# Earlier load and quantisation of the first FFN weight tile, with the weight staging slots swapped and the LayerNorm/transpose tail reordered

A Trainium2 kernel in raw Bass, reviewed for correctness before it was run.

## The reference

~~~python
import numpy as np
import jax
import jax.numpy as jnp
def _softmax(x, axis=-1):
    return jax.nn.softmax(x, axis=axis)
def _gelu(x):
    return jax.nn.gelu(x, approximate=True)
def _silu(x):
    return jax.nn.silu(x)
def _sigmoid(x):
    return jax.nn.sigmoid(x)
def _layernorm(x, axis=-1, eps=1e-05):
    m = jnp.mean(x, axis=axis, keepdims=True)
    v = jnp.var(x, axis=axis, keepdims=True)
    return (x - m) / jnp.sqrt(v + eps)
def _scatter_add(tgt, idx, src, axis=0):
    return tgt.at[idx].add(src)
def _segment_sum(src, seg, n):
    return jax.ops.segment_sum(src, seg, n)
kernel_name = 'mk_flamingo_gated_d1_seqx_r2_3d3e7c'
def setup_inputs(seed: int=0):
    np.random.seed(seed)
    _w = jnp.asarray
    def _rec_inputs():
        import jax
        import jax.numpy as jnp
        _rk = jax.random.key(seed)
        x = -0.0003929 + 0.9999 * jax.random.normal(jax.random.fold_in(_rk, 1), (8, 224, 1024), jnp.float32)
        _lenS = 224 - jax.random.randint(jax.random.fold_in(_rk, 7), (8,), 0, max(1, 224 // 4) + 1, jnp.int32)
        _lenS2 = 750 - jax.random.randint(jax.random.fold_in(_rk, 8), (8,), 0, max(1, 750 // 4) + 1, jnp.int32)
        _ctx_2048P = jax.random.normal(jax.random.fold_in(_rk, 11), (8, 16, 1024), jnp.float32)
        _ctx_2048c = jax.random.dirichlet(jax.random.fold_in(_rk, 511), 0.3 * jnp.ones((16,), jnp.float32), (8, 750))
        _ctx_2048t = jnp.einsum('bsk,bkd->bsd', _ctx_2048c, _ctx_2048P)
        _ctx_2048t = _ctx_2048t * jax.lax.rsqrt(jnp.mean(jnp.square(_ctx_2048t)) + 1e-12) * 0.953939
        ctx_2048 = -0.000514642 + 1.00011 * (_ctx_2048t + 0.3 * jax.random.normal(jax.random.fold_in(_rk, 611), (8, 750, 1024), jnp.float32))
        _g = jax.random.normal(jax.random.fold_in(_rk, 9001), (2, 1), jnp.float32)
        _g = jnp.sign(_g) * jnp.maximum(jnp.abs(_g), 1.0) + (_g == 0) * 1.0
        g_xattn = _g[0]
        g_ffn = _g[1]
        return (x, ctx_2048, g_xattn, g_ffn)
    x, ctx_2048, g_xattn, g_ffn = _rec_inputs()
    def _L0_xattn_setup():
        import jax, jax.numpy as jnp
        import numpy as np
        DIM = 1024
        NHEADS = 32
        HEAD_DIM = DIM // NHEADS
        EPS = 1e-06
        def _rmsnorm(t):
            return t * jax.lax.rsqrt(jnp.mean(t * t, axis=-1, keepdims=True) + EPS)
        key = jax.random.key(seed)
        kx, kc, kq, kk, kv = jax.random.split(key, 5)
        x = jax.random.normal(kx, (2, 2048, DIM), dtype=jnp.float32)
        context = jax.random.normal(kc, (2, 256, DIM), dtype=jnp.float32)
        std = 0.02
        Wq = jax.random.normal(kq, (DIM, DIM), dtype=jnp.float32) * std
        Wk = jax.random.normal(kk, (DIM, DIM), dtype=jnp.float32) * std
        Wv = jax.random.normal(kv, (DIM, DIM), dtype=jnp.float32) * std
        return {'x': x, 'context': context, 'Wq': Wq, 'Wk': Wk, 'Wv': Wv}
    _L0_xattn_all = _L0_xattn_setup()
    _L0_xattn_in = {k: v for k, v in _L0_xattn_all.items() if k in ('Wq', 'Wk', 'Wv')}
    del _L0_xattn_all
    def _L0_ffn_setup():
        import jax, jax.numpy as jnp
        import numpy as np
        EPS = 1e-08
        def _quantize(w):
            gamma = jnp.mean(jnp.abs(w))
            return jnp.clip(jnp.round(w / (gamma + EPS)), -1.0, 1.0)
        def _bitlinear(x, w):
            return jnp.matmul(x, _quantize(w).T)
        key = jax.random.key(seed)
        k1, k2, k3, k4 = jax.random.split(key, 4)
        d, h = (1024, 2816)
        x = jax.random.normal(k1, (4, 1024, d), dtype=jnp.float32)
        w1 = jax.random.normal(k2, (h, d), dtype=jnp.float32)
        w2 = jax.random.normal(k3, (h, d), dtype=jnp.float32)
        w3 = jax.random.normal(k4, (d, h), dtype=jnp.float32)
        return {'x': x, 'w1': w1, 'w2': w2, 'w3': w3}
    _L0_ffn_all = _L0_ffn_setup()
    _L0_ffn_in = {k: v for k, v in _L0_ffn_all.items() if k in ('w1', 'w2', 'w3')}
    del _L0_ffn_all
    return {'x': x, 'ctx_2048': ctx_2048, 'g_xattn': g_xattn, 'g_ffn': g_ffn, 'L0_xattn_Wq': _L0_xattn_in['Wq'], 'L0_xattn_Wk': _L0_xattn_in['Wk'], 'L0_xattn_Wv': _L0_xattn_in['Wv'], 'L0_ffn_w1': _L0_ffn_in['w1'], 'L0_ffn_w2': _L0_ffn_in['w2'], 'L0_ffn_w3': _L0_ffn_in['w3']}
def reference(x, ctx_2048, g_xattn, g_ffn, L0_xattn_Wq, L0_xattn_Wk, L0_xattn_Wv, L0_ffn_w1, L0_ffn_w2, L0_ffn_w3):
    import jax
    import jax.numpy as jnp
    def _L0_xattn_ref(x, context, Wq, Wk, Wv):
        import jax, jax.numpy as jnp
        import numpy as np
        DIM = 1024
        NHEADS = 32
        HEAD_DIM = DIM // NHEADS
        EPS = 1e-06
        def _rmsnorm(t):
            return t * jax.lax.rsqrt(jnp.mean(t * t, axis=-1, keepdims=True) + EPS)
        b, n, _ = x.shape
        m = context.shape[1]
        q = x @ Wq.T
        k_raw = context @ Wk.T
        v_raw = context @ Wv.T
        q = q.reshape(b, n, NHEADS, HEAD_DIM).transpose(0, 2, 1, 3)
        kv = jnp.concatenate([k_raw, v_raw], axis=-1)
        kv = kv.reshape(b, m, NHEADS, HEAD_DIM, 2)
        k = kv[..., 0].transpose(0, 2, 1, 3)
        v = kv[..., 1].transpose(0, 2, 1, 3)
        q = _rmsnorm(q)
        k = _rmsnorm(k)
        scale = HEAD_DIM ** (-0.5)
        scores = jnp.einsum('bhnd,bhmd->bhnm', q, k) * scale
        attn = jax.nn.softmax(scores, axis=-1)
        out = jnp.einsum('bhnm,bhmd->bhnd', attn, v)
        return out.transpose(0, 2, 1, 3).reshape(b, n, NHEADS * HEAD_DIM)
    def _L0_ffn_ref(x, w1, w2, w3):
        import jax, jax.numpy as jnp
        import numpy as np
        EPS = 1e-08
        def _quantize(w):
            gamma = jnp.mean(jnp.abs(w))
            return jnp.clip(jnp.round(w / (gamma + EPS)), -1.0, 1.0)
        def _bitlinear(x, w):
            return jnp.matmul(x, _quantize(w).T)
        x1 = _bitlinear(x, w1)
        x2 = _bitlinear(x, w2)
        hidden = jax.nn.sigmoid(x1) * x2
        return _bitlinear(hidden, w3)
    x = x + jnp.tanh(g_xattn[0]) * _L0_xattn_ref(_layernorm(x, axis=-1), ctx_2048, L0_xattn_Wq, L0_xattn_Wk, L0_xattn_Wv)
    x = x + jnp.tanh(g_ffn[0]) * _L0_ffn_ref(_layernorm(x, axis=-1), L0_ffn_w1, L0_ffn_w2, L0_ffn_w3)
    return x
_drawn_inputs = setup_inputs
def setup_inputs(seed=0):
    import zlib
    import numpy as np
    out = dict(_drawn_inputs(seed))
    spreads = {}
    factors = {}
    for name, (base, spread) in spreads.items():
        noise = np.random.default_rng([zlib.crc32(name.encode()), seed]).standard_normal(out[name].shape)
        drawn = base * np.exp(spread * noise) if base else spread * noise
        out[name] = jnp.asarray(drawn.astype(out[name].dtype))
    for name, factor in factors.items():
        out[name] = (out[name] * factor).astype(out[name].dtype)
    return out
~~~

## The kernel before

This version passed the check below.

Parts that the change does not touch are left out, as marked.

~~~python
from contextlib import ExitStack
import concourse.bass as bass
from concourse import mybir
ALU = mybir.AluOpType
ACT = mybir.ActivationFunctionType
AX_X = mybir.AxisListType.X
F32 = mybir.dt.float32
F32R = mybir.dt.float32r
F16 = mybir.dt.float16
BF16 = mybir.dt.bfloat16
P = 128
B, S, D = 8, 224, 1024
SK = 750
NH, DH = 32, 32
F = 2816
KC = D // P
TOK = B * S
NT = TOK // P
KT, KW = 6, 125
G, HG = 4, 8
GC = HG * DH
U = G * B
NQ = 4 * KT
VW = 3 * DH + 1
SHIFT = 5
LAG = 3
LNLAG = 3
QROWS = (P, S - P)
LT = 112
NL = TOK // LT
FJ = F // P
CH = ((0, 512), (512, 512), (1024, 512), (1536, 256))
MP = 2 * P
NM = TOK // MP
WPAIRS = 3 * FJ // 2
LN_EPS, RMS_EPS, Q_EPS = 1e-5, 1e-6, 1e-8
SCALE = float(DH) ** -0.5
ROOT = float(DH) ** 0.5
# ... lines 39 to 42 left out
def flamingo_kernel(nc, x_d, ctx_d, wq_d, wkv_d, wffn_d, gates_d, out_d):
    qst_d = nc.dram_tensor("q_stacks", [G, P, HG, TOK], F16, kind="Internal").ap()
    att_d = nc.dram_tensor("attention", [U, S, GC], F32, kind="Internal").ap()
    cn_d = nc.dram_tensor("x1_normalised", [TOK, 2, D], F16, kind="Internal").ap()
    x1_d = nc.dram_tensor("x_after_attention", [TOK, D], F32, kind="Internal").ap()
    hid_d = nc.dram_tensor("hidden", [P, FJ, 2, TOK], F16, kind="Internal").ap()
    top = ExitStack()
    def sem(name):
        return top.enter_context(nc.semaphore(name))
    def sb(scope, name, shape, dt):
        return scope.enter_context(nc.sbuf_tensor(name, shape, dt))
    with top:
# ... lines 55 to 74 left out
        ps = top.enter_context(nc.psum_tensor("ps", [P, 8, 512], F32))
# ... lines 76 to 173 left out
        att_saved = [sem(f"att_saved{i}") for i in range(2)]
        gsum_ready = sem("gsum_ready"); gmat_ready = sem("gmat_ready")
        gall_ready = sem("gall_ready"); thr_step = sem("thr_step")
        lx_in = [sem(f"lx_in{i}") for i in range(4)]
        x1_ready = sem("x1_ready"); ln_saved = [sem(f"ln_saved{i}") for i in range(4)]
        stage_in = [sem(f"stage_in{i}") for i in range(4)]
        lmv_ready = sem("lmv_ready"); lve_ready = sem("lve_ready")
        lrs_ready = sem("lrs_ready"); cn_ready = sem("cn_ready"); cnh_ready = sem("cnh_ready")
        cnl_ready = sem("cnl_ready"); cnT_ready = sem("cnT_ready")
        xnTh_ready = sem("xnTh_ready"); xnTl_ready = sem("xnTl_ready")
        w_in = [sem(f"w_in{i}") for i in range(2)]
        wneg_ready = sem("wneg_ready"); wquant_ready = sem("wquant_ready")
        h_ready = sem("h_ready"); sg_ready = sem("sg_ready"); hf_ready = sem("hf_ready")
        hh_ready = sem("hh_ready"); hl_ready = sem("hl_ready")
        hid_saved = [sem(f"hid_saved{i}") for i in range(2)]
# ... lines 189 to 192 left out
        def tiles_of_x(eng, step):
# ... lines 194 to 198 left out
            for i in (NT - 2, NT - 1):
                step(i, i % 2, i)
        def units(eng, unit, group=None):
            if group:
                group(0)
# ... lines 204 to 216 left out
            for b in range(B):
                unit((G - 1) * B + b, b % 2, 2, b, G - 1, b >= LNLAG)
            unit(U, 0, U, None, None, False)
            unit(U + 1, 1, U + 1, None, None, False)
        def projects(k):
            return k < U
# ... lines 223 to 225 left out
            if k == 0:
                return t >= n
            return k < U or (k == U and t < n)
        LN_FIRST = {10: 2, 11: 4, 12: 7, 13: 8}
        LN_SLOT = {10: 2, 11: 3, 12: 1, 13: 0, 14: 2, 15: 3}
        def ln_tiles(u, k, t, ln, stage):
            after = {"add": 0, "stats": 1, "norm": 2, "low": 2 if ln else 3}[stage]
            if ln:
                i = 2 * (u - (G - 1) * B - LNLAG)
                return [i + h for h in range(2) if t - 3 * h == after]
            return [i for i, n in LN_FIRST.items() if k >= U and n == (k - U) * KT + t - after]
        def ln_slot(i):
            return LN_SLOT.get(i, 0)
        def ln_uses(i):
            return sum(ln_slot(n) == ln_slot(i) for n in range(i))
        X_TRANSPOSED = ((0, 1, 2, 3, 4, 5, 6), (7, 8), (9, 10), (11, 12), (13,), (14, 15), (), ())
        X_OUT = (range(0, 9), range(9, 13), range(13, 16), ())
        def phase_a_over(eng):
            eng.wait_ge(qTa_ready, 2 * NT)
            eng.wait_ge(qTb_ready, 2 * NT)
            for c in range(2):
                eng.wait_ge(q_saved[c], 32 * NT)
        def phase_b_over(eng):
            eng.wait_ge(pv_done, NQ * U)
            eng.wait_ge(o_ready, 8 * U)
            eng.wait_ge(gall_ready, 1)
        block = top.enter_context(nc.Block())
        @block.sync
        def _(sp):
            sp.dma_start(gates[:, :], gates_d).then_inc(gates_in, 16)
            for i in range(2):
                sp.dma_start(xraw[:, i, :], x_d[i, :, :]).then_inc(x_in[i], 16)
# ... lines 258 to 268 left out
            def step_a(i, par, last):
                if not last:
                    sp.wait_ge(xn_ready, i + 1)
                    sp.dma_start(xraw[:, par, :], x_d[i + 2, :, :]).then_inc(x_in[par], 16)
                if not (isinstance(i, int) and i == 0):
                    save_q(2 * i - 2, i - 1, 0)
                    save_q(2 * i - 1, i - 1, 1)
            tiles_of_x(sp, step_a)
            for c in range(2):
                save_q(2 * NT - 2 + c, NT - 1, c)
                sp.wait_ge(q_saved[c], 32 * NT)
            def load_ctx(T, slot, idx):
                wait(sp, clo_ready, T - 2)
                sp.dma_start(craw[:, slot, :, :], ctx_d[idx, :, :, :]).then_inc(ctx_in[slot], 16)
            def save_att(a, par, qts=(0, 1)):
                sp.wait_ge(att_ready, 2 * a + 1 + qts[-1])
                for qt in qts:
                    n = QROWS[qt]
                    sp.dma_start(att_d[a, qt * P:qt * P + n, :],
                                 oatt[0:n, par, qt, :, :].rearrange("p h d -> p (h d)")
                                 ).then_inc(att_saved[par], 16)
            def ln_load(i):
                s, b = ln_slot(i), i // 2
                if ln_slot(i) == 0:
                    sp.wait_ge(wklo_ready, KC * G)
                else:
                    sp.wait_ge(kv_ready, KT * U)
                sp.wait_ge(att_saved[b % 2], 32 * (((G - 1) * B + b) // 2 + 1) - (16 if i == NL - 2 else 0))
                wait(sp, ln_saved[s], 32 * ln_uses(i))
                cx, ca, _ = ln_mem[s]
                sp.dma_start(cx[:, :], x_d.rearrange("i p d -> (i p) d")[i * LT:i * LT + LT, :]
                             ).then_inc(lx_in[s], 16)
                for g in range(G):
                    r0 = LT * (i % 2)
                    sp.dma_start(ca[:, GC * g:GC * g + GC], att_d[g * B + b, r0:r0 + LT, :]).then_inc(lx_in[s], 16)
            def ln_save(i):
                s = ln_slot(i)
                _, ca, cn = ln_mem[s]
                sp.wait_ge(cnl_ready, i + 1)
                sp.dma_start(x1_d[i * LT:i * LT + LT, :], ca[:, :]).then_inc(ln_saved[s], 16)
                sp.dma_start(cn_d[i * LT:i * LT + LT, :, :], cn[:, :, :]).then_inc(ln_saved[s], 16)
            def unit_b(u, par, k, b, g, ln):
                if projects(k):
                    for t in range(KT):
                        load_ctx(u * KT + t, (par * KT + t) % 3, b * KT + t)
                        if t == KT - 1:
                            if k >= 2:
                                sp.wait_ge(s_ready, (u - 1) * NQ)
                            sp.dma_start(qT[:, par, :, :],
                                         qst_d[g, :, :, bass.ds(b * S, S)]).then_inc(q_in[par], 16)
                        if t == 1 and k >= 2 and not (isinstance(u, int) and u == 2):
                            save_att(u - 3, 1 - par)
                        if ln and t in (1, 4):
                            i = 2 * (b - LNLAG) + t // 4
                            if i:
                                ln_save(i - 1)
                            ln_load(i)
                        if t == 2:
                            if k >= 2:
                                sp.wait_ge(gsum_ready, u * 2 - 2)
                            sp.dma_start(gbuf[:, par, :, :], wffn_d[u, :, :, :]).then_inc(gw_in[par], 16)
                if k == U:
                    load_ctx(U * KT, 0, 0)
                    sp.wait_ge(gsum_ready, 2 * U - 2)
                    sp.dma_start(gbuf[:, 0, :, :], wffn_d[U, :, :, :]).then_inc(gw_in[0], 16)
                if k == U:
                    save_att(U - 3, 1)
                    for i in (10, 11):
                        ln_load(i)
                    ln_save(9)
                    save_att(U - 2, 0)
                    for i in (12, 13):
                        ln_load(i)
                    ln_save(10)
                    ln_save(11)
            def prefetch_w(g):
                sp.wait_ge(wklo_ready, KC * g)
                sp.dma_start(wkraw[:, :, :], wkv_d[g, :, :, :]).then_inc(wk_in, 16)
            unit_b(0, 0, 0, 0, 0, False)
            prefetch_w(1)
            for u in range(1, 4):
                unit_b(u, u % 2, min(u, 2), u, 0, False)
            with sp.Fori(2, B // 2) as pair:
                for s in range(2):
                    unit_b(pair * 2 + s, s, 2, pair * 2 + s, 0, False)
            with sp.Fori(1, G - 1) as g:
                for s in range(2):
                    unit_b(g * B + s, s, 2, s, g, False)
                prefetch_w(g + 1)
                with sp.Fori(1, B // 2) as pair:
                    for s in range(2):
                        unit_b(g * B + pair * 2 + s, s, 2, pair * 2 + s, g, False)
            for b in range(B):
                unit_b((G - 1) * B + b, b % 2, 2, b, G - 1, b >= LNLAG)
            unit_b(U, 0, U, None, None, False)
            unit_b(U + 1, 1, U + 1, None, None, False)
            phase_b_over(sp)
            def load_w(j, s):
                for m in range(3):
                    sp.dma_start(wraw[:, s, m, :], wffn_d[m * (FJ // 2) + j, :, s, :]).then_inc(w_in[s], 16)
            def load_stage(i):
                s = ln_slot(i)
                sp.wait_ge(ln_saved[s], 32 * (ln_uses(i) + 1))
                wait(sp, cnT_ready, i - 3)
                sp.dma_start(stage[:, i % 4, :, :], cn_d[i * LT:i * LT + LT, :, :]).then_inc(stage_in[i % 4], 16)
            for i in range(4):
                load_stage(i)
            load_w(0, 0)
            load_stage(4)
            for qt in range(2):
                save_att(U - 1, 1, (qt,))
                ln_load(NL - 2 + qt)
                load_stage(5 + qt)
            ln_save(12)
            ln_save(13)
            load_w(0, 1)
            for i in range(7, 13):
                load_stage(i)
            ln_save(14)
            ln_save(15)
            for i in range(13, NL):
                load_stage(i)
            def save_hid(j, s):
                for c, (c0, n) in enumerate(CH):
                    sp.wait_ge(hl_ready, j * 4 + (c + 1))
                    sp.dma_start(hid_d[:, j, :, c0:c0 + n], hh[:, c % 2, :, 0:n]).then_inc(hid_saved[c % 2], 16)
            with sp.Fori(1, FJ // 2) as pair:
                for s in range(2):
                    sp.wait_ge(wquant_ready, pair * 6 + (3 * s - 3))
                    load_w(pair, s)
                    save_hid(pair * 2 + (s - 2), s)
            for s in range(2):
                save_hid(FJ - 2 + s, s)
            for s in range(2):
                sp.wait_ge(hid_saved[s], 32 * FJ)
            def load_hid(m, par):
                sp.dma_start(hid[:, par, :, :, :], hid_d[:, :, :, bass.ds(m * MP, MP)]).then_inc(hid_in[par], 16)
# ... lines 406 to 431 left out
        def _(pool):
# ... lines 433 to 476 left out
            o_step = sem("o_step")
            def attend_out(a, par, qt):
                n = QROWS[qt]
                o = oraw[0:n, par, qt, :, :]
                done = a * 8 + 4 * qt
                if qt == 0:
                    pool.wait_ge(o_ready, a * 8 + 8)
                    wait(pool, att_saved[par], (a - par) * 16)
                wait(pool, att_ready, a * 2 + qt)
                pool.tensor_tensor(osum[0:n, :, :], o[:, :, 0:DH], o[:, :, 2 * DH:3 * DH], ALU.add
                                   ).then_inc(o_step, 1)
# ... lines 488 to 498 left out
            def ln_add(i):
                s = ln_slot(i)
                cx, ca, _ = ln_mem[s]
                pool.wait_ge(lx_in[s], 80 * (ln_uses(i) + 1))
                pool.tensor_tensor(ca[:, :], ca[:, :], cx[:, :], ALU.add).then_inc(x1_ready, 1)
            def ln_rstd(i):
# ... lines 505 to 510 left out
            def ln_low(i):
                cx, _, cn = ln_mem[ln_slot(i)]
                pool.wait_ge(cnh_ready, i + 1)
                pool.tensor_tensor(cn[:, 1, :], cx[:, :], cn[:, 0, :], ALU.subtract).then_inc(cnl_ready, 1)
            def unit_b(u, par, k, b, g, ln):
                for t in range(KT):
# ... lines 517 to 535 left out
        def _(act):
# ... lines 537 to 547 left out
            def w_high(g):
                act.wait_ge(wk_in, g * 16 + 16)
                if not isinstance(g, int):
                    act.wait_ge(kv_ready, g * (B * KT))
                for kc in range(KC):
                    act.activation(wkhi[:, kc, :], wkraw[:, kc, :], ACT.Copy).then_inc(wkhi_ready, 1)
# ... lines 554 to 585 left out
            phase_a_over(act)
            def ln_high(i):
                cx, _, cn = ln_mem[ln_slot(i)]
                act.wait_ge(cn_ready, i + 1)
# ... lines 590 to 598 left out
            def unit_b(u, par, k, b, g, ln):
                for r in range(NQ):
# ... lines 601 to 605 left out
                    def value_high():
                        wait(act, pv_done, (u - 1) * NQ - 2 if t == 1 else (u - 1) * NQ if t > 1
                             else (u - 2) * NQ)
                        act.activation(val[0:KW, vp, vt, :, DH:2 * DH],
                                       bank(pt)[0:KW, GC:2 * GC].rearrange("p (h d) -> p h d", d=DH),
# ... lines 611 to 619 left out
                    if j == 1 and projects(k):
                        tn = par * KT + t + 1
                        slot = tn % 3
                        uses = (u - par) * 32 + 16 * (tn // 3 + 1)
                        ctx_high(u * KT + (t + 1), tn % 2, slot, uses)
                    if j == 3 and behind(k, t, 1):
                        act.wait_ge(vres_ready, Tb + 1)
# ... lines 627 to 633 left out
                    if r % 6 == 2 and attends(k, r, 14):
                        w = (r - 14) // 6
                        pr, op = (w % 4), (par if w < 0 else 1 - par)
                        act.wait_ge(pv_done, (u - 1) * NQ + 6 * w + 6)
                        if w == 0:
                            wait(act, att_ready, (u - 2) * 2)
                        for qt, n in enumerate(QROWS):
                            c0 = 2 * VW * qt
                            act.activation(oraw[0:n, op, qt, 2 * pr:2 * pr + 2, :],
                                           bank(6 + pr % 2)[0:n, c0:c0 + 2 * VW].rearrange(
                                               "p (h d) -> p h d", d=VW), ACT.Copy).then_inc(o_ready, 1)
                    if attends(k, r, SHIFT + 1):
                        e = r - SHIFT - 1
                        R = (u - 1) * NQ + e
# ... lines 648 to 653 left out
                    if attends(k, r, SHIFT):
                        e = r - SHIFT
                        R = (u - 1) * NQ + e
# ... lines 657 to 661 left out
                    if j == 1 and t == 1 and behind(k, t, 1):
                        value_high()
                    if j == (1 if ln else 3):
                        for i in ln_tiles(u, k, t, ln, "norm"):
                            ln_high(i)
            units(act, unit_b, group_b)
            phase_b_over(act)
            def x_out(i):
                act.wait_ge(cnT_ready, i + 1)
                act.activation(xnTh[:, :, i * LT:i * LT + LT],
                               bank(4 + 2 * (i % 2), F16).rearrange("p (k n) -> p k n", n=P)[:, :, 0:LT],
                               ACT.Copy).then_inc(xnTh_ready, 1)
            def hidden(j, first):
                for c, (c0, n) in enumerate(CH):
                    m = j * 4 + c
                    if first:
                        for i in X_OUT[c]:
                            x_out(i)
                            if i in (7, 8):
                                ln_high(i + 7)
                    act.wait_ge(h_ready, m + 1)
                    wait(act, hf_ready, m - 1)
                    act.activation(sg[:, c % 2, 0:n], bank(c % 2)[:, 0:n], ACT.Sigmoid).then_inc(sg_ready, 1)
                    act.wait_ge(hf_ready, m + 1)
                    if not (first and c < 2):
                        act.wait_ge(hid_saved[c % 2], j * 32 + 16 * (c // 2))
                    act.activation(hh[:, c % 2, 0, 0:n], hf[:, c % 2, 0:n], ACT.Copy).then_inc(hh_ready, 1)
            hidden(0, True)
            with act.Fori(1, FJ) as j:
                hidden(j, False)
        @block.vector
        def _(dve):
            def x_norm(i, par):
                dve.wait_ge(x_in[par], (i - par) * 8 + 16)
                wait(dve, mv_ready, i)
# ... lines 697 to 701 left out
            def x_norm2(i, par):
                dve.wait_ge(xrs_ready, i + 1)
                wait(dve, xT_ready, i)
                dve.tensor_scalar(xn[:, :], xraw[:, par, :], bag[:, par, 0:1], xrs[:, par, :], ALU.subtract,
                                  ALU.mult).then_inc(xn_ready, 1)
            def x_low(i, par):
                dve.wait_ge(xhi_ready, i + 1)
                dve.tensor_tensor(xlo[:, par, :], ps[:, 0:2, :].rearrange("p b n -> p (b n)"),
                                  xhi[:, par, :].bitcast(F32), ALU.subtract).then_inc(xlo_ready, 1)
            x_norm(0, 0)
            x_norm(1, 1)
            x_norm2(0, 0)
            x_low(0, 0)
            for kc in range(KC):
                dve.wait_ge(wqhi_ready, kc + 1)
                dve.tensor_tensor(wqlo[:, kc, :], wqraw[:, kc % 4, :], wqhi[:, kc, :].bitcast(F32),
                                  ALU.subtract).then_inc(wqlo_ready, 1)
            x_norm2(1, 1)
            def half_sums(h):
# ... lines 721 to 729 left out
            def half_low(h, c):
                dve.wait_ge(qhi_ready, h + 1)
                dve.tensor_tensor(qnat[:, c, :, 1:4:2, :],
                                  qhat[:, :, :].unsqueeze(2).to_broadcast([P, 16, 2, DH]),
                                  qnat[:, c, :, 0:4:2, :], ALU.subtract).then_inc(qlo_ready, 1)
            def half_out(h, i, c):
                dve.wait_ge(qT_ready, h + 1)
                if not isinstance(i, int) or i > 0:
                    dve.wait_ge(q_saved[c], i * 32)
                dve.tensor_copy(qTs[:, c, 8:16, :], bank(5 + 2 * c, F16).rearrange("p (h n) -> p h n", n=P)
                                ).then_inc(qTb_ready, 1)
            def step_a(i, par, last):
                first = isinstance(i, int) and i == 0
                for c in range(2):
                    h = 2 * i + c
# ... lines 745 to 760 left out
            def w_low(g):
                for kc in range(KC):
                    dve.wait_ge(wkhi_ready, g * KC + (kc + 1))
                    dve.tensor_tensor(wklo[:, kc, :], wkraw[:, kc, :], wkhi[:, kc, :].bitcast(F32),
                                      ALU.subtract).then_inc(wklo_ready, 1)
            w_low(0)
            phase_a_over(dve)
            dve.memset(val[:, :, :, :, 3 * DH:VW], 1.0).then_inc(v3_ready, 1)
            def ln_stats(i):
                s = ln_slot(i)
                ca = ln_mem[s][1]
                dve.wait_ge(x1_ready, i + 1)
# ... lines 773 to 776 left out
                dve.bn_aggr(cag[:, s, :], cst[:, :, :]).then_inc(lmv_ready, 1)
            def ln_norm(i):
                s = ln_slot(i)
                cx, ca, _ = ln_mem[s]
                dve.wait_ge(lrs_ready, i + 1)
                dve.tensor_scalar(cx[:, :], ca[:, :], cag[:, s, 0:1], crs[:, s, :], ALU.subtract, ALU.mult
                                  ).then_inc(cn_ready, 1)
            def ctx_low(T, par, slot):
                dve.wait_ge(chi_ready, T + 1)
                dve.tensor_tensor(clo[:, par, :, :], craw[:, slot, :, :], chi[:, par, :, :].bitcast(F32),
                                  ALU.subtract).then_inc(clo_ready, 1)
            ctx_low(0, 0, 0)
            def group_b(g):
                if not (isinstance(g, int) and g == 0):
                    w_low(g)
            def weight_sums():
                dve.wait_ge(gsum_ready, 2 * WPAIRS)
                dve.tensor_reduce(gmat[:, :], gsum[:, :].rearrange("p (m n) -> p m n", m=3), AX_X, ALU.add
                                  ).then_inc(gmat_ready, 1)
            def thresholds():
                dve.wait_ge(gall_ready, 1)
                dve.tensor_scalar(thr[:, 0, :], bank(0)[:, 0:3], 1.0 / (F * D), Q_EPS, ALU.mult, ALU.add
                                  ).then_inc(thr_step, 1)
                dve.wait_ge(thr_step, 1)
                dve.tensor_scalar(thr[:, 1, :], thr[:, 0, :], 0.5, None, ALU.mult).then_inc(thr_step, 1)
                dve.tensor_scalar(thr[:, 2, :], thr[:, 0, :], -0.5, None, ALU.mult).then_inc(thr_step, 1)
            def unit_b(u, par, k, b, g, ln):
                for r in range(NQ):
                    t, j = r // 4, r % 4
                    Tb = u * KT + (t - 1)
                    pt = (par * KT + t - 1) % 2
                    vt = (t - 1) % KT
                    vp = par if t >= 1 else 1 - par
                    if k == U and r == 20:
                        weight_sums()
                    if k == U + 1 and r == 4:
                        thresholds()
                    if j == 0 and behind(k, t, 2):
                        dve.wait_ge(khi_ready, Tb)
                        dve.tensor_tensor(knat[0:KW, 1 - pt, :, 2:4, :],
                                          khat[0:KW, :, :].unsqueeze(2).to_broadcast([KW, HG, 2, DH]),
                                          knat[0:KW, 1 - pt, :, 0:2, :], ALU.subtract).then_inc(klo_ready, 1)
                    if j == 0 and behind(k, t, 1):
                        dve.wait_ge(ksq_ready, Tb + 1)
                        wait(dve, krs_ready, Tb)
                        dve.tensor_reduce(kss[0:KW, :], ksq[0:KW, :, :], AX_X, ALU.add).then_inc(kss_ready, 1)
                    if j == (2 if t == 1 else 1) and behind(k, t, 1):
                        dve.wait_ge(v1_ready, Tb + 1)
                        if k or t > 1:
                            dve.wait_ge(v3_ready, Tb + 1)
                        dve.tensor_tensor(vres[0:KW, :, :],
                                          bank(pt)[0:KW, GC:2 * GC].rearrange("p (h d) -> p h d", d=DH),
                                          val[0:KW, vp, vt, :, DH:2 * DH], ALU.subtract
                                          ).then_inc(vres_ready, 1)
                    if j == 1 and projects(k):
                        tn = par * KT + t + 1
                        ctx_low(u * KT + (t + 1), tn % 2, tn % 3)
                    if j == 2 and behind(k, t, 1):
                        dve.wait_ge(krs_ready, Tb + 1)
# ... lines 836 to 840 left out
                    if j == 2 and behind(k, t, 2):
                        tt = (t - 2) % KT
                        kp = par if t >= 2 else 1 - par
                        dve.wait_ge(kT_ready, Tb)
                        wait(dve, s_ready, (u - 1) * NQ if t >= 2 else (u - 2) * NQ)
                        dve.tensor_copy(kst[:, kp, :, tt * KW:tt * KW + KW],
                                        bank(2, F16).rearrange("p (h n) -> p h n", n=P)[:, :, 0:KW]
                                        ).then_inc(kst_ready, 1)
                    if j == 3 and behind(k, t, 1):
                        dve.wait_ge(v2_ready, Tb + 1)
                        dve.tensor_tensor(val[0:KW, vp, vt, :, 0:DH], vres[0:KW, :, :],
                                          val[0:KW, vp, vt, :, 2 * DH:3 * DH], ALU.subtract
                                          ).then_inc(v3_ready, 1)
                    if r in (7, 15) and k <= U:
# ... lines 855 to 857 left out
                        dve.tensor_reduce(gsum[:, bass.ds(u * 2 + a, 1)], gbuf[:, par, a, :], AX_X, ALU.add,
                                          apply_absolute_value=True).then_inc(gsum_ready, 1)
                    if attends(k, r, SHIFT + 1):
                        e = r - SHIFT - 1
                        dve.wait_ge(phi_ready, (u - 1) * NQ + e + 1)
                        dve.tensor_tensor(plo[0:KW, e % 6, :, :],
                                          pf[0:KW, e % 6, :].rearrange("p (t n) -> p t n", t=2),
                                          phi[0:KW, e % 6, :, :], ALU.subtract).then_inc(plo_ready, 1)
                    if j == (0 if ln else 2):
                        for i in ln_tiles(u, k, t, ln, "stats"):
                            ln_stats(i)
                    if j == (0 if ln else 3):
                        for i in ln_tiles(u, k, t, ln, "norm"):
                            ln_norm(i)
            units(dve, unit_b, group_b)
            dve.wait_ge(thr_step, 3)
            dve.wait_ge(tanh_ready, 1)
            phase_b_over(dve)
            def x_out(i):
                dve.wait_ge(cnT_ready, i + 1)
                dve.tensor_copy(xnTl[:, :, i * LT:i * LT + LT],
                                bank(5 + 2 * (i % 2), F16).rearrange("p (k n) -> p k n", n=P)[:, :, 0:LT]
                                ).then_inc(xnTl_ready, 1)
            def quantise(j, pair, s, ms=range(3)):
                dve.wait_ge(w_in[s], pair * 48 + 48)
                for m in ms:
                    n = j * 3 + m
                    wait(dve, wquant_ready, n)
                    dve.tensor_scalar(wneg[:, :], wraw[:, s, m, :], thr[:, 2, m:m + 1], None, ALU.is_lt
                                      ).then_inc(wneg_ready, 1)
                    dve.wait_ge(wneg_ready, n + 1)
                    if m < 2:
                        if m == 0:
                            wait(dve, h_ready, (j - 1) * 4)
                        dst = w12q[:, s, m, :, :].rearrange("p k n -> p (k n)")
                    else:
                        if isinstance(j, int) and j == 0:
                            for n in (12, 13):
                                dve.wait_ge(ln_saved[ln_slot(n)], 32 * (ln_uses(n) + 1))
                        dst = w3q[:, j, :]
                    dve.scalar_tensor_tensor(out=dst, in0=wraw[:, s, m, :], scalar=thr[:, 1, m:m + 1],
                                             in1=wneg[:, :], op0=ALU.is_gt, op1=ALU.subtract
                                             ).then_inc(wquant_ready, 1)
            def hidden(j, first):
                for c, (c0, n) in enumerate(CH):
                    m = j * 4 + c
                    if first and c:
                        for i in X_OUT[c]:
                            x_out(i)
                        quantise(1, 0, 1, (c - 1,))
                    dve.wait_ge(sg_ready, m + 1)
                    if not (first and c < 2):
                        dve.wait_ge(hl_ready, m - 1)
                    dve.tensor_tensor(hf[:, c % 2, 0:n], bank(2 + c % 2)[:, 0:n], sg[:, c % 2, 0:n], ALU.mult
                                      ).then_inc(hf_ready, 1)
                    dve.wait_ge(hh_ready, m + 1)
                    dve.tensor_tensor(hh[:, c % 2, 1, 0:n], hf[:, c % 2, 0:n], hh[:, c % 2, 0, 0:n],
                                      ALU.subtract).then_inc(hl_ready, 1)
            for i in range(5):
                x_out(i)
            quantise(0, 0, 0, (0, 1))
            for i in range(5, 8):
                x_out(i)
            ln_stats(14)
            ln_norm(14)
            x_out(8)
            ln_stats(15)
            ln_norm(15)
            quantise(0, 0, 0, (2,))
            hidden(0, True)
            with dve.Fori(1, FJ // 2) as pair:
                quantise(pair * 2, pair, 0)
                hidden(pair * 2 - 1, False)
                quantise(pair * 2 + 1, pair, 1)
                hidden(pair * 2, False)
            hidden(FJ - 1, False)
            def result(m, par, first):
                for tt in range(2):
                    dve.wait_ge(y_ready, m * 2 + tt + 1)
                    dve.wait_ge(x1_in[tt], m * 16 + 16)
                    if not first:
                        dve.wait_ge(out_saved[tt], m * 16)
                    b0 = 4 * par + 2 * tt
                    dve.scalar_tensor_tensor(out=ob[:, tt, :], in0=ps[:, b0:b0 + 2, :].rearrange("p b n -> p (b n)"),
# ... lines 942 to 948 left out
        def _(pe):
# ... lines 950 to 978 left out
            def step_a(i, par, last):
                first = isinstance(i, int) and i == 0
                for c in range(2):
                    q_half(2 * i + c, i, par, c, first and c == 0)
# ... lines 983 to 991 left out
            def unit_b(u, par, k, b, g, ln):
                for r in range(NQ):
                    t, j = r // 4, r % 4
                    T = u * KT + t
                    pt = (par * KT + t) % 2
                    if k == U + 1 and r == 0:
                        pe.wait_ge(gmat_ready, 1)
# ... lines 999 to 1014 left out
                    if attends(k, r, SHIFT):
# ... lines 1016 to 1018 left out
                        R = (u - 1) * NQ + e
                        if e in (0, 1, 2):
                            pe.wait_ge(kst_ready, (u - 1) * KT + 2 * c + 2)
                        if e == 0:
                            pe.wait_ge(q_in[ap], (u - 1 - ap) * 8 + 16)
# ... lines 1024 to 1031 left out
                    if attends(k, r, SHIFT + LAG):
# ... lines 1033 to 1035 left out
                        R = (u - 1) * NQ + e
                        sl = e % 6
                        pair = hd // 2
                        if e == 0:
                            pe.wait_ge(v3_ready, u * KT + 1)
                        if e % 6 == 0 and not (k == 1 and e < 12):
                            pe.wait_ge(o_ready, (u - 1) * 8 + 2 * (e // 6) - 2)
# ... lines 1043 to 1056 left out
                    if j == 1 and behind(k, t, 2):
                        pn = pt
                        pe.wait_ge(klo_ready, T - 1)
                        wait(pe, kst_ready, T - 2)
                        for h in range(HG):
                            mm = pe.transpose(bank(2, F16)[:, h * P:h * P + KW],
# ... lines 1063 to 1078 left out
            def hidden(j, s, first):
                if first:
                    pe.wait_ge(thr_step, 3)
                pe.wait_ge(wquant_ready, j * 3 + 2)
                for c, (c0, n) in enumerate(CH):
                    if first:
# ... lines 1085 to 1088 left out
                    for m in range(2):
# ... lines 1090 to 1094 left out
                        if first and m == 0:
                            for i in X_TRANSPOSED[2 * c + 1]:
                                xn_transpose(i)
                    mm.then_inc(h_ready, 1)
                    if first and c < 3:
                        for i in X_TRANSPOSED[2 * c + 2]:
# ... lines 1101 to 1103 left out
            with pe.Fori(1, FJ // 2) as pair:
                for s in range(2):
                    hidden(pair * 2 + s, s, False)
            pe.wait_ge(wquant_ready, 3 * FJ)
            pe.wait_ge(hf_ready, 4 * FJ)
            def result(m, par, first):
                pe.wait_ge(hid_in[par], (m - par) * 8 + 16)
# ... lines 1111 to 1127 left out
def kernel(x, ctx_2048, g_xattn, g_ffn, L0_xattn_Wq, L0_xattn_Wk, L0_xattn_Wv, L0_ffn_w1, L0_ffn_w2, L0_ffn_w3):
# ... lines 1129 to 1148 left out
    args = [nc.dram_tensor(n, a.shape, F32, kind="ExternalInput").ap() for n, a in arrays.items()]
    out = nc.dram_tensor("out", (TOK, D), F32, kind="ExternalOutput").ap()
# ... lines 1151 to 1154 left out
~~~

## The change

The change hides the start of the FFN phase under the end of attention. The first weight triple is loaded while unit U is still running, into the half of `wraw` that becomes free first, and its w1 and w2 parts are quantised inside unit U+1 right after the thresholds are known. With that work out of the tail, the transposes, evacuations and last two LayerNorm tiles are regrouped so that the first hidden chunk can start after five token tiles. Staging loads on the sync queue are interleaved to match.

~~~diff
--- before.py
+++ after.py
@@ -237,10 +237,10 @@
         def ln_slot(i):
             return LN_SLOT.get(i, 0)
         def ln_uses(i):
             return sum(ln_slot(n) == ln_slot(i) for n in range(i))
-        X_TRANSPOSED = ((0, 1, 2, 3, 4, 5, 6), (7, 8), (9, 10), (11, 12), (13,), (14, 15), (), ())
-        X_OUT = (range(0, 9), range(9, 13), range(13, 16), ())
+        X_TRANSPOSED = ((0, 1, 2, 3, 4), (5, 6, 7), (8, 9, 10), (11, 12), (13,), (14, 15), (), ())
+        X_OUT = (range(0, 11), range(11, 13), range(13, 16), ())
         def phase_a_over(eng):
             eng.wait_ge(qTa_ready, 2 * NT)
             eng.wait_ge(qTb_ready, 2 * NT)
             for c in range(2):
@@ -286,8 +286,11 @@
                     n = QROWS[qt]
                     sp.dma_start(att_d[a, qt * P:qt * P + n, :],
                                  oatt[0:n, par, qt, :, :].rearrange("p h d -> p (h d)")
                                  ).then_inc(att_saved[par], 16)
+            def load_w(j, s):
+                for m in range(3):
+                    sp.dma_start(wraw[:, 1 - s, m, :], wffn_d[m * (FJ // 2) + j, :, s, :]).then_inc(w_in[s], 16)
             def ln_load(i):
                 s, b = ln_slot(i), i // 2
                 if ln_slot(i) == 0:
                     sp.wait_ge(wklo_ready, KC * G)
@@ -338,8 +341,11 @@
                     ln_save(9)
                     save_att(U - 2, 0)
                     for i in (12, 13):
                         ln_load(i)
+                    sp.wait_ge(gsum_ready, 2 * WPAIRS)
+                    sp.wait_ge(kst_ready, KT * U)
+                    load_w(0, 0)
                     ln_save(10)
                     ln_save(11)
             def prefetch_w(g):
                 sp.wait_ge(wklo_ready, KC * g)
@@ -362,32 +368,32 @@
                 unit_b((G - 1) * B + b, b % 2, 2, b, G - 1, b >= LNLAG)
             unit_b(U, 0, U, None, None, False)
             unit_b(U + 1, 1, U + 1, None, None, False)
             phase_b_over(sp)
-            def load_w(j, s):
-                for m in range(3):
-                    sp.dma_start(wraw[:, s, m, :], wffn_d[m * (FJ // 2) + j, :, s, :]).then_inc(w_in[s], 16)
             def load_stage(i):
                 s = ln_slot(i)
                 sp.wait_ge(ln_saved[s], 32 * (ln_uses(i) + 1))
                 wait(sp, cnT_ready, i - 3)
                 sp.dma_start(stage[:, i % 4, :, :], cn_d[i * LT:i * LT + LT, :, :]).then_inc(stage_in[i % 4], 16)
             for i in range(4):
                 load_stage(i)
-            load_w(0, 0)
             load_stage(4)
-            for qt in range(2):
-                save_att(U - 1, 1, (qt,))
-                ln_load(NL - 2 + qt)
-                load_stage(5 + qt)
+            save_att(U - 1, 1, (0,))
+            ln_load(NL - 2)
+            load_stage(5)
+            load_stage(6)
+            save_att(U - 1, 1, (1,))
+            ln_load(NL - 1)
+            load_stage(7)
+            load_stage(8)
             ln_save(12)
             ln_save(13)
+            for i in range(9, 12):
+                load_stage(i)
             load_w(0, 1)
-            for i in range(7, 13):
-                load_stage(i)
             ln_save(14)
             ln_save(15)
-            for i in range(13, NL):
+            for i in range(12, NL):
                 load_stage(i)
             def save_hid(j, s):
                 for c, (c0, n) in enumerate(CH):
                     sp.wait_ge(hl_ready, j * 4 + (c + 1))
@@ -676,10 +682,10 @@
                     m = j * 4 + c
                     if first:
                         for i in X_OUT[c]:
                             x_out(i)
-                            if i in (7, 8):
-                                ln_high(i + 7)
+                            if i in (4, 7):
+                                ln_high(14 if i == 4 else 15)
                     act.wait_ge(h_ready, m + 1)
                     wait(act, hf_ready, m - 1)
                     act.activation(sg[:, c % 2, 0:n], bank(c % 2)[:, 0:n], ACT.Sigmoid).then_inc(sg_ready, 1)
                     act.wait_ge(hf_ready, m + 1)
@@ -788,8 +794,28 @@
             ctx_low(0, 0, 0)
             def group_b(g):
                 if not (isinstance(g, int) and g == 0):
                     w_low(g)
+            def quantise(j, pair, s, ms=range(3)):
+                dve.wait_ge(w_in[s], pair * 48 + 48)
+                for m in ms:
+                    n = j * 3 + m
+                    wait(dve, wquant_ready, n)
+                    dve.tensor_scalar(wneg[:, :], wraw[:, 1 - s, m, :], thr[:, 2, m:m + 1], None, ALU.is_lt
+                                      ).then_inc(wneg_ready, 1)
+                    dve.wait_ge(wneg_ready, n + 1)
+                    if m < 2:
+                        if m == 0:
+                            wait(dve, h_ready, (j - 1) * 4)
+                        dst = w12q[:, s, m, :, :].rearrange("p k n -> p (k n)")
+                    else:
+                        if isinstance(j, int) and j == 0:
+                            for n in (12, 13):
+                                dve.wait_ge(ln_saved[ln_slot(n)], 32 * (ln_uses(n) + 1))
+                        dst = w3q[:, j, :]
+                    dve.scalar_tensor_tensor(out=dst, in0=wraw[:, 1 - s, m, :], scalar=thr[:, 1, m:m + 1],
+                                             in1=wneg[:, :], op0=ALU.is_gt, op1=ALU.subtract
+                                             ).then_inc(wquant_ready, 1)
             def weight_sums():
                 dve.wait_ge(gsum_ready, 2 * WPAIRS)
                 dve.tensor_reduce(gmat[:, :], gsum[:, :].rearrange("p (m n) -> p m n", m=3), AX_X, ALU.add
                                   ).then_inc(gmat_ready, 1)
@@ -810,8 +836,10 @@
                     if k == U and r == 20:
                         weight_sums()
                     if k == U + 1 and r == 4:
                         thresholds()
+                    if k == U + 1 and r == 6:
+                        quantise(0, 0, 0, (0, 1))
                     if j == 0 and behind(k, t, 2):
                         dve.wait_ge(khi_ready, Tb)
                         dve.tensor_tensor(knat[0:KW, 1 - pt, :, 2:4, :],
                                           khat[0:KW, :, :].unsqueeze(2).to_broadcast([KW, HG, 2, DH]),
@@ -877,28 +905,8 @@
                 dve.wait_ge(cnT_ready, i + 1)
                 dve.tensor_copy(xnTl[:, :, i * LT:i * LT + LT],
                                 bank(5 + 2 * (i % 2), F16).rearrange("p (k n) -> p k n", n=P)[:, :, 0:LT]
                                 ).then_inc(xnTl_ready, 1)
-            def quantise(j, pair, s, ms=range(3)):
-                dve.wait_ge(w_in[s], pair * 48 + 48)
-                for m in ms:
-                    n = j * 3 + m
-                    wait(dve, wquant_ready, n)
-                    dve.tensor_scalar(wneg[:, :], wraw[:, s, m, :], thr[:, 2, m:m + 1], None, ALU.is_lt
-                                      ).then_inc(wneg_ready, 1)
-                    dve.wait_ge(wneg_ready, n + 1)
-                    if m < 2:
-                        if m == 0:
-                            wait(dve, h_ready, (j - 1) * 4)
-                        dst = w12q[:, s, m, :, :].rearrange("p k n -> p (k n)")
-                    else:
-                        if isinstance(j, int) and j == 0:
-                            for n in (12, 13):
-                                dve.wait_ge(ln_saved[ln_slot(n)], 32 * (ln_uses(n) + 1))
-                        dst = w3q[:, j, :]
-                    dve.scalar_tensor_tensor(out=dst, in0=wraw[:, s, m, :], scalar=thr[:, 1, m:m + 1],
-                                             in1=wneg[:, :], op0=ALU.is_gt, op1=ALU.subtract
-                                             ).then_inc(wquant_ready, 1)
             def hidden(j, first):
                 for c, (c0, n) in enumerate(CH):
                     m = j * 4 + c
                     if first and c:
@@ -914,16 +922,16 @@
                     dve.tensor_tensor(hh[:, c % 2, 1, 0:n], hf[:, c % 2, 0:n], hh[:, c % 2, 0, 0:n],
                                       ALU.subtract).then_inc(hl_ready, 1)
             for i in range(5):
                 x_out(i)
-            quantise(0, 0, 0, (0, 1))
+            ln_stats(14)
+            ln_norm(14)
             for i in range(5, 8):
                 x_out(i)
-            ln_stats(14)
-            ln_norm(14)
-            x_out(8)
             ln_stats(15)
             ln_norm(15)
+            for i in range(8, 11):
+                x_out(i)
             quantise(0, 0, 0, (2,))
             hidden(0, True)
             with dve.Fori(1, FJ // 2) as pair:
                 quantise(pair * 2, pair, 0)
~~~

## The check

The check is the build for the chip, then a run in the instruction-level simulator with its race detector on. The run must end, and the outputs must be finite and agree with the reference within bounds. The ways it can end:

A. it passes
B. a data race: two accesses to the same memory (SBUF, PSUM or DRAM) that nothing orders, a PSUM bank conflict among them
C. a semaphore race: a wait that different increments can meet, or an increment or clear that is not ordered with a wait and can change what the wait sees
D. deadlock or hang: instructions wait on each other for ever, whether the build finds the cycle, the simulator stops, or the run times out
E. NaN or inf turns up in an output or on the way
F. wrong values: finite, but they differ from the reference by more than the check allows
G. a read of memory that was never written or still holds another tile's data, or an access out of bounds
H. the build refuses the kernel: no space, an operand or instruction that the hardware rules do not allow, or a check of the builder such as low-precision accumulation
I. the chip stops the program with an error

## The review, before the run

**Thresholds against the moved quantise (least trusted).** `thresholds()` runs on the vector engine at `k == U + 1 and r == 4`. It writes `thr[:, 0]`, waits `thr_step` 1, then writes `thr[:, 1]` (count 2) and `thr[:, 2]` (count 3).

Previously every `quantise` call stood after `dve.wait_ge(thr_step, 3)`, which follows `units(dve, unit_b, group_b)`. The new call at `r == 6` stands before that wait. Its first `tensor_scalar` reads `thr[:, 2, m:m + 1]`, and the following `scalar_tensor_tensor` reads `thr[:, 1, m:m + 1]`.

The waits in front of the first read are:
- `w_in[0] >= 48`, set by DMAs that depend on `gsum_ready` and `kst_ready`, both reached in unit U before the thresholds exist;
- `wait(dve, wquant_ready, 0)`, which has nothing to wait for.

Between r=4 and r=6 the vector queue holds only the last two `plo` subtractions (e = -2 and -1), which wait on `phi_ready` from ScalarE. Nothing visible makes those increments depend on `thr_step`. `ln_norm(11)` falls at r=3, before the thresholds. LayerNorm tile 12 reaches its stats only at t=2.

So no semaphore orders the write of `thr[:, 2]` before its read. Program order on one engine is not completion. The Trainium skill's VectorE page says the DRAIN does not make a same-engine read-after-write safe, with a `[P,1]` scalar operand as its example. It adds that one intervening op cures it on silicon, so the chip may give right numbers here.

The kernel treats such pairs as needing semaphores even across intervening ops: `dve.wait_ge(gsum_ready, 2 * WPAIRS)`, `dve.wait_ge(v3_ready, Tb + 1)` before `vres`, `dve.wait_ge(hl_ready, m - 1)` before `hf`, and the `thr_step` 1 wait itself. A race detector with the same rule reports this pair.

**Overlays.** `load_w(0, 0)` now writes `wraw[:, 1]` before `phase_b_over(sp)`. It is guarded by `gsum_ready` 66 (33 units × 2), `kst_ready` 192, and `kv_ready` 192 through `ln_load`. `w12q[:, 0]` and `wneg` are now written before `phase_b_over(dve)`. The allocations are in left-out lines. A tenant still live in the attention tail would also be a race, so this stays partly open.

**Slot swap.** Load and both reads use `1 - s`, while `w_in[s]` and `w12q[:, s]` keep `s`. `load_w(pair, 0)` waits `6*pair - 3`, the count after weight tile `2*pair - 2`, the last user of that slot. Consistent.

**Deadlock.**
- The r=6 wait needs SP to pass `ln_save(9)`, `save_att(U-2)`, `gsum_ready` 66 (unit U, r=15) and `kst_ready` 192 (unit U, t=1). None needs unit U+1 vector work past r=6.
- In the tail, `load_stage(8)` needs `cnT_ready` 5, given by the first transpose group 0–4. `ln_load(14)` comes before `load_stage(5)`, so `ln_stats(14)` after `x_out(4)` can proceed.
- `load_stage(9..11)` need counts 6–8, given by group 5–7. `load_stage(12)` needs 9, given by tile 8 after chunk 0.
- ScalarE's `ln_high(14)` after tile 4 and `ln_high(15)` after tile 7 match the vector order. No cycle found.

**Chunk coverage.** Chunks end at tokens 512, 1024, 1536 and 1792, needing 5, 10, 14 and 16 tiles. The new `X_TRANSPOSED` delivers 5, 11, 14 and 16 in time. Both engines evacuate 0–10, then 11–12, then 13–15.

**Other counts.** `wquant_ready` still advances three per weight tile in order. `w3q[:, 0]` keeps its `ln_saved` waits. The rebinding of `n` there comes after its last use.

**Numerics and shapes.** Formulas, dtypes and extents are unchanged. The moved functions are defined before use.

Chances: A 0.16, B 0.74, C 0.02, D 0.03, E 0.01, F 0.02, G 0.01, H 0.01, I 0.00.

Forecast: B.

## The result

The version failed with a data race.

~~~text
RaceCondition: Single-core race (core 0)
READ(thr) without proper synchronization with prior op WRITE(thr) which is DVE instruction #2452, but this READ is only synchronized with DVE instructions through #2450.
Prior Instruction I-10587 : DVE TensorScalarPtr out=[dt.float32@thr_set+6:[[9, 128], [1, 3]]] in=[dt.float32@thr_set:[[9, 128], [1, 3]], -0.5] op0=AluOpType.mult reverse0=False op1=AluOpType.bypass reverse1=False apply_transpose=False is_tensor_scalar_addr=False is_scalar_tensor_tensor=False is_tensor_tensor_scan=False negate_second_output=False  update:S[thr_step]++1
Current Instruction I-10593 : DVE TensorScalarPtr wait:S[w_in0]>=48 out=[dt.bfloat16@wneg_set:[[1024, 128], [1, 1024]]] in=[dt.float32@wraw_set+3072:[[6144, 128], [1, 1024]], dt.float32@thr_set+6:[[9, 128], [1, 1]]] op0=AluOpType.is_lt reverse0=False op1=AluOpType.bypass reverse1=False apply_transpose=False is_tensor_scalar_addr=False is_scalar_tensor_tensor=False is_tensor_tensor_scan=False negate_second_output=False  update:S[wneg_ready]++1
~~~

## The repair

A later version passed the same check. Against the failing version:

~~~diff
--- before.py
+++ after.py
@@ -820,18 +820,19 @@
                 dve.tensor_reduce(gmat[:, :], gsum[:, :].rearrange("p (m n) -> p m n", m=3), AX_X, ALU.add
                                   ).then_inc(gmat_ready, 1)
             def thresholds():
                 dve.wait_ge(gall_ready, 1)
                 dve.tensor_scalar(thr[:, 0, :], bank(0)[:, 0:3], 1.0 / (F * D), Q_EPS, ALU.mult, ALU.add
                                   ).then_inc(thr_step, 1)
                 dve.wait_ge(thr_step, 1)
                 dve.tensor_scalar(thr[:, 1, :], thr[:, 0, :], 0.5, None, ALU.mult).then_inc(thr_step, 1)
                 dve.tensor_scalar(thr[:, 2, :], thr[:, 0, :], -0.5, None, ALU.mult).then_inc(thr_step, 1)
+                dve.wait_ge(thr_step, 3)
             def unit_b(u, par, k, b, g, ln):
                 for r in range(NQ):
                     t, j = r // 4, r % 4
                     Tb = u * KT + (t - 1)
                     pt = (par * KT + t - 1) % 2
                     vt = (t - 1) % KT
                     vp = par if t >= 1 else 1 - par
                     if k == U and r == 20:
                         weight_sums()
@@ -892,19 +893,18 @@
                                           pf[0:KW, e % 6, :].rearrange("p (t n) -> p t n", t=2),
                                           phi[0:KW, e % 6, :, :], ALU.subtract).then_inc(plo_ready, 1)
                     if j == (0 if ln else 2):
                         for i in ln_tiles(u, k, t, ln, "stats"):
                             ln_stats(i)
                     if j == (0 if ln else 3):
                         for i in ln_tiles(u, k, t, ln, "norm"):
                             ln_norm(i)
             units(dve, unit_b, group_b)
-            dve.wait_ge(thr_step, 3)
             dve.wait_ge(tanh_ready, 1)
             phase_b_over(dve)
             def x_out(i):
                 dve.wait_ge(cnT_ready, i + 1)
                 dve.tensor_copy(xnTl[:, :, i * LT:i * LT + LT],
                                 bank(5 + 2 * (i % 2), F16).rearrange("p (k n) -> p k n", n=P)[:, :, 0:LT]
                                 ).then_inc(xnTl_ready, 1)
             def hidden(j, first):
                 for c, (c0, n) in enumerate(CH):
~~~

## Which parts matter

Each of these was run through the same check:

- only the part of the repair at lines 829 to 829 (from `def unit_b(u, par, k, b, g, ln):`) of the failing version: passed the check
- only the part of the repair at lines 901 to 901 (from `dve.wait_ge(thr_step, 3)`) of the failing version: failed with a data race, as before

## Why

The change moves `quantise(0, 0, 0, (0, 1))` ahead of the wait that protected its threshold operands.

**Before the change.** Each `quantise` call came after `units(dve, unit_b, group_b)` and `dve.wait_ge(thr_step, 3)`. `thresholds()` raises `thr_step` once per write: 1 for `thr[:, 0, :]`, 2 for `thr[:, 1, :]`, 3 for `thr[:, 2, :]`. At count 3 all three writes had completed before `quantise` read any threshold.

**After the change.** In unit U+1, `thresholds()` is called at `r == 4` and the new `quantise` at `r == 6`. `dve.wait_ge(thr_step, 3)` still stands after the whole of `units`. The first instruction of that `quantise` is the `tensor_scalar` into `wneg` with `thr[:, 2, m:m + 1]` as scalar. Inside `quantise` it has two waits before it:
- `dve.wait_ge(w_in[s], pair * 48 + 48)` covers the weight DMAs, not the threshold writes;
- `wait(dve, wquant_ready, n)` with n = 0 follows no earlier quantisation.

**Reading the message.**
- The write is to `thr_set+6` with factor -0.5. A row of `thr` has nine floats, so offset 6 is `thr[:, 2, :]`.
- The read has `wait:S[w_in0]>=48`, takes `wraw_set+3072` (slot 1, row 0) and `thr_set+6` with one element. That is the `wneg` instruction for m = 0.
- The write is DVE instruction #2452 and the read is ordered only through #2450. The three threshold writes are consecutive in code. If they are numbered so, #2450 is `thr[:, 0, :]`, the only one a wait (`dve.wait_ge(thr_step, 1)`) had covered.

The two `plo` subtractions that appear to lie between depend on `attends`, whose definition is left out. Their `phi_ready` waits gave no later ordering, as the bound #2450 shows.

The detector names only this pair. The later read of `thr[:, 1, ...]` follows `dve.wait_ge(wneg_ready, n + 1)`. By the "through" wording of the message, that wait probably orders all earlier DVE work too, but no run shows this separately.

**The repair.** It puts `dve.wait_ge(thr_step, 3)` at the end of `thresholds()`, before every `quantise` call on the vector queue. Applied alone, this part passed. The three increments sit on the three writes themselves, so the wait holds until they have completed. It is real ordering, not a way round the check.

The other part removes the wait after `units`. Alone it failed with a data race as before, since it adds no ordering. With the first part in place the old wait is redundant on the same queue, and the complete repair passed without it.

The swapped `wraw` slots, the early `load_w(0, 0)`, the new transpose groups and the reordered sync queue are untouched by the repair. The repaired version passed with them, so the check finds no fault there. What shares memory with `wraw`, `w12q` and `wneg` is in left-out lines and is not settled here by reading.

## On a chip

It could do harm: the VectorE skill page reports that a `[P,1]` scalar operand read right after its write on the same engine, with no semaphore, is stale, which here would compare the w1 part of the first weight tile with old bytes in the `is_lt` step. The same page says one intervening DVE op removes that, and the code seems to have two `plo` subtractions in between, so the values may well come out right; no chip run is shown.

## The review in hindsight

The review was right and named the exact pair. The deciding step was "Previously every `quantise` call stood after `dve.wait_ge(thr_step, 3)`", followed by listing the two waits left in front of the first read and finding that neither follows from the threshold writes. It then checked that the ops between `r == 4` and `r == 6` brought no ordering, and the bound #2450 in the message agrees.

One support was looser than it reads. Among the examples of "such pairs", the waits on `v3_ready` before `vres` and on `hl_ready` before `hf` guard a buffer against being overwritten while an earlier instruction still reads it. The closer examples of a read after a write were `gsum_ready`, the `thr_step` 1 wait, and `dve.wait_ge(wneg_ready, n + 1)` inside `quantise` itself.

The overlay doubt left "partly open" did not show up: the repaired version passed with those parts unchanged.

## What to carry to other kernels

When a call is moved earlier on an engine's queue, list the waits it passes on the way up and check each operand the call reads or writes against them. A wait left at the old place no longer protects the call, even when producer and consumer run on the same engine. Two vector instructions in program order still need a semaphore wait or an explicit drain for a read after a write; a wait placed next to the producer stays in front of later readers on the same queue when they are moved, while readers on other engines need a wait of their own.
